# Attention loop restructured from half-pair steps to whole head pairs, with background work paced by a new quota and the attT slots reduced

A Trainium2 kernel in Tile, reviewed for correctness before it was run.

## The reference

~~~python
import numpy as np
import jax
import jax.numpy as jnp
def _softmax(x, axis=-1):
    return jax.nn.softmax(x, axis=axis)
def _gelu(x):
    return jax.nn.gelu(x, approximate=True)
def _silu(x):
    return jax.nn.silu(x)
def _sigmoid(x):
    return jax.nn.sigmoid(x)
def _layernorm(x, axis=-1, eps=1e-5):
    m = jnp.mean(x, axis=axis, keepdims=True)
    v = jnp.var(x, axis=axis, keepdims=True)
    return (x - m) / jnp.sqrt(v + eps)
def _scatter_add(tgt, idx, src, axis=0):
    return tgt.at[idx].add(src)
def _segment_sum(src, seg, n):
    return jax.ops.segment_sum(src, seg, n)
kernel_name = 'mk_adj_resnorm_d2_adj_512_b98d68'
def setup_inputs(seed: int = 0):
    np.random.seed(seed)
    _w = jnp.asarray
    def _rec_inputs():
        import jax
        import jax.numpy as jnp
        _gk = jax.random.key(seed)
        x = -0.0002928 + 1 * jax.random.normal(jax.random.fold_in(_gk, 1), (32, 512, 512), jnp.float32)
        _a = jax.random.bernoulli(jax.random.fold_in(_gk, 2), 0.0625, (512, 512))
        _a = jnp.logical_or(_a, jnp.swapaxes(_a, -1, -2))
        _a = jnp.logical_or(_a, jnp.eye(512, dtype=bool))
        _af = _a.astype(jnp.float32)
        adj = _af
        return x, adj
    x, adj = _rec_inputs()
    def _L0_gnn_setup():
        import jax, jax.numpy as jnp
        import numpy as np
        B, N, D = (4, 2048, 512)
        H, HD = (8, 64)
        key = jax.random.key(seed)
        ks = jax.random.split(key, 6)
        x = jax.random.normal(ks[0], (B, N, D), dtype=jnp.float32)
        adj = (jax.random.uniform(ks[1], (N, N)) < 0.1).astype(jnp.float32)
        adj = jnp.maximum(adj, jnp.eye(N, dtype=jnp.float32))
        s = 0.02
        Wq = jax.random.normal(ks[2], (D, H * HD), dtype=jnp.float32) * s
        Wk = jax.random.normal(ks[3], (D, H * HD), dtype=jnp.float32) * s
        Wv = jax.random.normal(ks[4], (D, H * HD), dtype=jnp.float32) * s
        bq = jnp.zeros((H * HD,), dtype=jnp.float32)
        bk = jnp.zeros((H * HD,), dtype=jnp.float32)
        bv = jnp.zeros((H * HD,), dtype=jnp.float32)
        return {'x': x, 'adj': adj, 'Wq': Wq, 'bq': bq, 'Wk': Wk, 'bk': bk, 'Wv': Wv, 'bv': bv}
    _L0_gnn_all = _L0_gnn_setup()
    _L0_gnn_in = {k: v for k, v in _L0_gnn_all.items() if k in ('Wq', 'bq', 'Wk', 'bk', 'Wv', 'bv', )}
    del _L0_gnn_all
    def _L1_gnn_setup():
        import jax, jax.numpy as jnp
        import numpy as np
        B, N, D, O = (8, 4096, 512, 512)
        key = jax.random.key(seed)
        k1, k2, k3, k4 = jax.random.split(key, 4)
        x = jax.random.normal(k1, (B, N, D), dtype=jnp.float32)
        adj = jax.random.uniform(k2, (N, N), dtype=jnp.float32)
        weight = jax.random.normal(k3, (D, O), dtype=jnp.float32) * 0.02
        bias = jax.random.normal(k4, (O,), dtype=jnp.float32) * 0.02
        return {'x': x, 'adj': adj, 'weight': weight, 'bias': bias}
    _L1_gnn_all = _L1_gnn_setup()
    _L1_gnn_in = {k: v for k, v in _L1_gnn_all.items() if k in ('weight', 'bias', )}
    del _L1_gnn_all
    return {
        "x": x,
        "adj": adj,
        "L0_gnn_Wq": _L0_gnn_in["Wq"],
        "L0_gnn_bq": _L0_gnn_in["bq"],
        "L0_gnn_Wk": _L0_gnn_in["Wk"],
        "L0_gnn_bk": _L0_gnn_in["bk"],
        "L0_gnn_Wv": _L0_gnn_in["Wv"],
        "L0_gnn_bv": _L0_gnn_in["bv"],
        "L1_gnn_weight": _L1_gnn_in["weight"],
        "L1_gnn_bias": _L1_gnn_in["bias"],
    }
def reference(x, adj, L0_gnn_Wq, L0_gnn_bq, L0_gnn_Wk, L0_gnn_bk, L0_gnn_Wv, L0_gnn_bv, L1_gnn_weight, L1_gnn_bias):
    import jax
    import jax.numpy as jnp
    def _L0_gnn_ref(x, adj, Wq, bq, Wk, bk, Wv, bv):
        import jax, jax.numpy as jnp
        import numpy as np
        B, N, D = (4, 2048, 512)
        H, HD = (8, 64)
        b, n, _ = x.shape
        q = (x @ Wq + bq).reshape(b, n, H, HD)
        k = (x @ Wk + bk).reshape(b, n, H, HD)
        v = (x @ Wv + bv).reshape(b, n, H, HD)
        scores = jnp.einsum('bihd,bjhd->bhij', q, k) / jnp.sqrt(jnp.float32(HD))
        mask = jnp.where(adj == 0, jnp.float32(-1000000000.0), jnp.float32(0.0))
        scores = scores + mask[None, None, :, :]
        weights = jax.nn.softmax(scores, axis=-1)
        out = jnp.einsum('bhij,bjhd->bihd', weights, v)
        return out.reshape(b, n, H * HD)
    def _L1_gnn_ref(x, adj, weight, bias):
        import jax, jax.numpy as jnp
        import numpy as np
        B, N, D, O = (8, 4096, 512, 512)
        y = jnp.einsum('nm,bmd->bnd', adj, x)
        out = jnp.einsum('bnd,do->bno', y, weight) + bias
        return out
    x = _layernorm(x + _L0_gnn_ref(x, adj, L0_gnn_Wq, L0_gnn_bq, L0_gnn_Wk, L0_gnn_bk, L0_gnn_Wv, L0_gnn_bv), axis=-1)
    x = _layernorm(x + _L1_gnn_ref(x, adj, L1_gnn_weight, L1_gnn_bias), axis=-1)
    return x
~~~

## The kernel before

This version passed the check below.

~~~python
from contextlib import ExitStack
import concourse.bass as bass
import concourse.tile as tile
from concourse import mybir
from concourse.masks import make_identity
from concourse._compat import with_exitstack
FP = mybir.dt.float32
FR = mybir.dt.float32r
I32 = mybir.dt.int32
U8 = mybir.dt.uint8
AF = mybir.ActivationFunctionType
ALU = mybir.AluOpType
AX = mybir.AxisListType
EPS = 1e-5
NEG = -1.0e9
P = 128
HD = 64
GROUP = 4
BOUND = 1.0e20
def load_row(nc, pool, v, name):
    t = pool.tile([P, v.shape[0]], FP, name=name)
    nc.sync.dma_start(t, bass.AP(tensor=v.tensor, offset=v.offset, ap=[[0, P], [1, v.shape[0]]]))
    return t
def load_col(nc, pool, v, name):
    t = pool.tile([P, v.shape[0] // P], FP, name=name)
    nc.sync.dma_start(t, v.rearrange("(c p) -> p c", p=P))
    return t
def load_weight(pool, w, name, queue):
    t = pool.tile([P, w.shape[0] // P, w.shape[1]], FP, name=name)
    queue.dma_start(t, w.rearrange("(c p) f -> p c f", p=P))
    return t
@with_exitstack
def general_kernel(ctx: ExitStack, tc, x, adj, Wq, bq, Wk, bk, Wv, bv, W1, b1, out):
    nc = tc.nc
    B, N, D = x.shape
    H = Wq.shape[1] // HD
    NB, DB = N // P, D // P
    root = float(HD) ** 0.5
    consts = ctx.enter_context(tc.tile_pool(name="g_consts", bufs=1))
    work = ctx.enter_context(tc.tile_pool(name="g_work", bufs=1))
    psum = ctx.enter_context(tc.tile_pool(name="g_psum", bufs=1, space=bass.MemoryType.PSUM))
    ident = consts.tile([P, P], FP, name="g_ident")
    make_identity(nc, ident)
    eps = consts.tile([P, 1], FP, name="g_eps")
    nc.gpsimd.memset(eps, EPS)
    wq = load_weight(consts, Wq, "g_wq", nc.scalar)
    wk = load_weight(consts, Wk, "g_wk", nc.sync)
    wv = load_weight(consts, Wv, "g_wv", nc.scalar)
    w1 = load_weight(consts, W1, "g_w1", nc.scalar)
    bq_c = load_col(nc, consts, bq, "g_bq")
    bk_c = load_col(nc, consts, bk, "g_bk")
    bv_r = load_row(nc, consts, bv, "g_bv")
    b1_r = load_row(nc, consts, b1, "g_b1")
    adj_s = consts.tile([P, NB, N], FP, name="g_adj")
    nc.sync.dma_start(adj_s, adj.rearrange("(c p) m -> p c m", p=P))
    mask = consts.tile([P, NB, N], FP, name="g_mask")
    nc.vector.tensor_scalar(mask, adj_s, 0.0, NEG * root, op0=ALU.is_equal, op1=ALU.mult)
    def transpose(dst, src):
        for c in range(NB):
            pt = psum.tile([P, NB, P], FP, name="g_pt")
            for m in range(NB):
                nc.tensor.transpose(pt[:, m, :], src[:, c, m * P:(m + 1) * P], ident)
            nc.vector.tensor_copy(dst[:, :, c * P:(c + 1) * P], pt)
    def product(dst, left, right, bias=None, col=None):
        for r in range(NB):
            pm = psum.tile([P, N], FP, name="g_pm")
            for d in range(DB):
                nc.tensor.matmul(pm, left[:, d, r * P:(r + 1) * P], right[:, d, :],
                                 start=(d == 0), stop=(d == DB - 1))
            if bias is not None:
                nc.vector.tensor_add(dst[:, r, :], pm, bias)
            elif col is not None:
                nc.vector.tensor_scalar(dst[:, r, :], pm, col[:, r:r + 1], None, op0=ALU.add)
            else:
                nc.vector.tensor_copy(dst[:, r, :], pm)
    def norm(rows):
        stat = work.tile([P, NB, 2], FP, name="g_stat")
        for c in range(NB):
            st = work.tile([P, nc.vector.BN_STATS_DIM], FP, name="g_bnst")
            nc.vector.bn_stats(st, rows[:, c, :])
            nc.vector.bn_aggr(stat[:, c, :], st)
        rstd = work.tile([P, NB], FP, name="g_rstd")
        nc.scalar.activation(rstd, stat[:, :, 1], AF.Sqrt, bias=eps)
        nc.vector.reciprocal(rstd, rstd)
        for c in range(NB):
            nc.vector.tensor_scalar(rows[:, c, :], rows[:, c, :], stat[:, c, 0:1], rstd[:, c:c + 1],
                                    op0=ALU.subtract, op1=ALU.mult)
    adjT = consts.tile([P, NB, N], FP, name="g_adjT")
    transpose(adjT, adj_s)
    with tc.For_i(0, B, 1) as b:
        rows = work.tile([P, NB, D], FP, name="g_x")
        nc.sync.dma_start(rows, x[bass.ds(b, 1)].rearrange("o (c p) d -> p (o c) d", p=P))
        flip = work.tile([P, NB, N], FP, name="g_flip")
        transpose(flip, rows)
        q = work.tile([P, NB, N], FP, name="g_q")
        k = work.tile([P, NB, N], FP, name="g_k")
        v = work.tile([P, NB, D], FP, name="g_v")
        product(q, wq, flip, col=bq_c)
        product(k, wk, flip, col=bk_c)
        product(v, flip, wv, bias=bv_r)
        for c in range(NB):
            for h in range(H):
                lanes, hp = slice((h % 2) * HD, (h % 2 + 1) * HD), h // 2
                ps = psum.tile([P, N], FP, name="g_ps")
                nc.tensor.matmul(ps, q[lanes, hp, c * P:(c + 1) * P], k[lanes, hp, :], start=True, stop=True)
                neg = work.tile([P, N], FP, name="g_neg")
                nmax = work.tile([P, 1], FP, name="g_nmax")
                total = work.tile([P, 1], FP, name="g_sum")
                nc.vector.tensor_tensor_reduce(neg, ps, mask[:, c, :], scale=-1.0 / root, scalar=3.0e38,
                                               op0=ALU.add, op1=ALU.min, accum_out=nmax)
                e = work.tile([P, 1, N], FP, name="g_e")
                nc.scalar.activation(e[:, 0, :], neg, AF.Exp, bias=nmax, scale=-1.0, accum_out=total)
                pt = psum.tile([P, NB, P], FP, name="g_pt")
                for j in range(NB):
                    nc.tensor.transpose(pt[:, j, :], e[:, 0, j * P:(j + 1) * P], ident)
                et = work.tile([P, NB, P], FP, name="g_et")
                nc.vector.tensor_copy(et, pt)
                po = psum.tile([P, HD], FP, name="g_po")
                for j in range(NB):
                    nc.tensor.matmul(po, et[:, j, :], v[:, j, h * HD:(h + 1) * HD],
                                     start=(j == 0), stop=(j == NB - 1))
                nc.vector.reciprocal(total, total)
                att = work.tile([P, HD], FP, name="g_att")
                nc.vector.tensor_scalar(att, po, total, None, op0=ALU.mult)
                row = rows[:, c, h * HD:(h + 1) * HD]
                nc.vector.tensor_add(row, row, att)
        norm(rows)
        y = work.tile([P, NB, N], FP, name="g_flip")
        product(y, rows, adjT)
        for c in range(NB):
            nc.vector.tensor_add(rows[:, c, :], rows[:, c, :], b1_r)
        z = work.tile([P, NB, D], FP, name="g_v")
        product(z, y, w1)
        nc.vector.tensor_add(rows, rows, z)
        norm(rows)
        nc.sync.dma_start(out[bass.ds(b, 1)].rearrange("o (c p) d -> p (o c) d", p=P), rows)
def gnn_resnorm_kernel(tc, *args):
    nc = tc.nc
    with tc.tile_pool(name="verdict", bufs=1) as keep:
        verdict = keep.tile([1, 1], I32, name="verdict")
        fast_kernel(tc, verdict, *args)
        amiss = nc.values_load(verdict[0:1, 0:1], min_val=0, max_val=1,
                               skip_runtime_bounds_check_because="it is a comparison's result, 0 or 1")
        with tc.If(amiss > 0):
            general_kernel(tc, *args)
@with_exitstack
def fast_kernel(ctx: ExitStack, tc, verdict, x, adj, Wq, bq, Wk, bk, Wv, bv, W1, b1, out):
    nc = tc.nc
    B, N, D = x.shape
    H = Wq.shape[1] // HD
    HP = H // 2
    NB = N // P
    DB = D // P
    assert N == 512 and D == 512 and H * HD == D
    root = float(HD) ** 0.5
    consts = ctx.enter_context(tc.tile_pool(name="consts", bufs=1))
    work = ctx.enter_context(tc.tile_pool(name="work", bufs=2))
    psum = ctx.enter_context(tc.tile_pool(name="psum", bufs=1, space=bass.MemoryType.PSUM))
    ctx.enter_context(tc.manual_schedule())
    def bank(*shape):
        return psum.tile([P, *shape], FP, name="bank", tag="bank", bufs=3)
    X = {}
    def load(b, by_block=False):
        X[b] = work.tile([P, NB, D], FP, name="xs", bufs=4)
        if by_block:
            for c in range(NB):
                nc.sync.dma_start(X[b][:, c, :], x[b, c * P:(c + 1) * P, :])
        else:
            nc.sync.dma_start(X[b], x[b].rearrange("(c p) d -> p c d", p=P))
    load(0, by_block=True)
    wq = load_weight(consts, Wq, "wq", nc.sync)
    wk = load_weight(consts, Wk, "wk", nc.sync)
    bq_c = load_col(nc, consts, bq, "bq_c")
    bk_c = load_col(nc, consts, bk, "bk_c")
    adj_s = work.tile([P, NB, N], FP, name="yT", bufs=1)
    nc.sync.dma_start(adj_s, adj.rearrange("(c p) m -> p c m", p=P))
    wv = load_weight(consts, Wv, "wv", nc.sync)
    bv_r = load_row(nc, consts, bv, "bv_r")
    for b in range(1, min(3, B)):
        load(b)
    w1 = load_weight(consts, W1, "w1", nc.sync)
    b1_r = load_row(nc, consts, b1, "b1_r")
    ident = consts.tile([P, P], FP, name="ident")
    make_identity(nc, ident)
    ones = consts.tile([P, P // GROUP], FP, name="ones")
    nc.gpsimd.memset(ones, 1.0)
    eps = consts.tile([P, 1], FP, name="eps")
    nc.gpsimd.memset(eps, EPS)
    sums = consts.tile([P, B * (H // GROUP)], FP, name="sums")
    inverses = consts.tile([P, NB, GROUP], FP, name="inverses")
    nc.gpsimd.memset(inverses, 0.0)
    adjT = consts.tile([P, NB, N], FR, name="adjT")
    inexact = consts.tile([P, NB], FP, name="inexact")
    edge = consts.tile([P, NB, N], U8, name="edge")
    def adjacency(c):
        pt = bank(NB, P)
        for m in range(NB):
            nc.tensor.transpose(pt[:, m, :], adj_s[:, c, m * P:(m + 1) * P], ident)
        block = adjT[:, :, c * P:(c + 1) * P]
        nc.vector.tensor_copy(block, pt)
        cut = work.tile([P, NB, P], FP, name="attT", bufs=3)
        nc.vector.tensor_tensor(cut, pt, block.bitcast(FP), op=ALU.not_equal)
        nc.vector.tensor_reduce(inexact[:, c:c + 1], cut, axis=AX.XY, op=ALU.add)
        nc.vector.tensor_scalar(edge[:, :, c * P:(c + 1) * P], pt, 0.0, None, op0=ALU.not_equal)
    XT, QT, KT, V = {}, {}, {}, {}
    def x_transpose(b, c):
        if c == 0:
            XT[b] = work.tile([P, DB, N], FP, name="xT", bufs=1)
        pt = bank(DB, P)
        for d in range(DB):
            nc.tensor.transpose(pt[:, d, :], X[b][:, c, d * P:(d + 1) * P], ident)
        nc.scalar.activation(XT[b][:, :, c * P:(c + 1) * P], pt, AF.Copy)
    def project_qk(b, hp, which):
        w, bias, store, name = (wq, bq_c, QT, "qT") if which == 0 else (wk, bk_c, KT, "kT")
        if hp == 0:
            store[b] = work.tile([P, HP, N], FP, name=name)
        pm = bank(N)
        for d in range(DB):
            nc.tensor.matmul(pm, w[:, d, hp * P:(hp + 1) * P], XT[b][:, d, :],
                             start=(d == 0), stop=(d == DB - 1))
        if which == 0:
            nc.scalar.activation(store[b][:, hp, :], pm, AF.Identity, bias=bias[:, hp:hp + 1])
        else:
            nc.vector.tensor_scalar(store[b][:, hp, :], pm, bias[:, hp:hp + 1], None, op0=ALU.add)
    def project_v(b, c):
        if c == 0:
            V[b] = work.tile([P, NB, D], FP, name="v")
        pm = bank(D)
        for d in range(DB):
            nc.tensor.matmul(pm, XT[b][:, d, c * P:(c + 1) * P], wv[:, d, :],
                             start=(d == 0), stop=(d == DB - 1))
        nc.vector.tensor_add(V[b][:, c, :], pm, bv_r)
    def flips(b):
        return [(x_transpose, b, c) for c in range(NB)] if b < B else []
    def projections(b):
        if b >= B:
            return []
        units = [(project_qk, b, hp, w) for hp in range(HP) for w in range(2)]
        return units + [(project_v, b, c) for c in range(NB)]
    STAT, HIGH, LOW = {}, {}, {}
    def statistics(b, which, c):
        if b + which not in STAT:
            STAT[b + which] = work.tile([P, 2 * NB, 2], FP, name="stat", bufs=3)
        st = work.tile([P, nc.vector.BN_STATS_DIM], FP, name="bnst")
        nc.vector.bn_stats(st, X[b][:, c, :])
        nc.vector.bn_aggr(STAT[b + which][:, which * NB + c, :], st)
    def normalise(t, slots):
        lo, hi = slots[0], slots[-1] + 1
        rstd = work.tile([P, 2 * NB], FP, name="rstd")
        nc.scalar.activation(rstd[:, lo:hi], STAT[t][:, lo:hi, 1], AF.Sqrt, bias=eps)
        nc.vector.reciprocal(rstd[:, lo:hi], rstd[:, lo:hi])
        for slot in slots:
            row = X[t - slot // NB][:, slot % NB, :]
            nc.vector.tensor_scalar(row, row, STAT[t][:, slot, 0:1], rstd[:, slot:slot + 1],
                                    op0=ALU.subtract, op1=ALU.mult)
    def split(b):
        high = HIGH[b] = work.tile([P, NB, D], FR, name="high", bufs=1)
        low = LOW[b] = work.tile([P, NB, D], FR, name="low", bufs=1)
        nc.scalar.activation(high, X[b], AF.Copy)
        nc.vector.tensor_sub(low, X[b], high.bitcast(FP))
    def store(b, blocks=None):
        for c in blocks or ():
            nc.sync.dma_start(out[b, c * P:(c + 1) * P, :], X[b][:, c, :])
        if blocks is None:
            nc.sync.dma_start(out[b].rearrange("(c p) d -> p c d", p=P), X[b])
    YT = {}
    def aggregate(b, d):
        if d == 0:
            YT[b] = work.tile([P, DB, N], FP, name="yT", bufs=1)
        pm = bank(N)
        for part in (LOW[b], HIGH[b]):
            for m in range(NB):
                nc.tensor.matmul(pm, part[:, m, d * P:(d + 1) * P], adjT[:, m, :],
                                 start=(part is LOW[b] and m == 0), stop=(part is HIGH[b] and m == NB - 1))
        nc.scalar.activation(YT[b][:, d, :], pm, AF.Copy)
        if d == DB - 1:
            for c in range(NB):
                nc.gpsimd.tensor_add(X[b][:, c, :], X[b][:, c, :], b1_r)
    def convolve(b, c):
        pm = bank(D)
        for d in range(DB):
            nc.tensor.matmul(pm, YT[b][:, d, c * P:(c + 1) * P], w1[:, d, :],
                             start=(d == 0), stop=(d == DB - 1))
        nc.vector.tensor_add(X[b][:, c, :], pm, X[b][:, c, :])
        statistics(b, 1, c)
    def aggregation(b):
        return [(aggregate, b, d) for d in range(DB)] if b >= 0 else []
    def convolution(b):
        return [(convolve, b, c) for c in range(NB)] if b >= 0 else []
    E, ES, PO, AT, TOTAL, INVERSE = {}, {}, {}, {}, {}, {}
    def scores(b, hp, half):
        for j in (2 * half, 2 * half + 1):
            ps = psum.tile([P, 2, N], FP, name="ps", bufs=2)
            for s in range(2):
                lanes = slice(s * HD, (s + 1) * HD)
                nc.tensor.matmul(ps[:, s, :], KT[b][lanes, hp, j * P:(j + 1) * P], QT[b][lanes, hp, :],
                                 start=True, stop=True)
            e = E[b, hp, j] = work.tile([P, 2, N], FP, name="e", bufs=6)
            nc.scalar.activation(e, ps, AF.Exp, scale=1.0 / root)
            nc.vector.tensor_mul(e, e, edge[:, j, None, :].to_broadcast([P, 2, N]))
            if j == 1:
                ES[b, hp] = work.tile([P, 2, N], FP, name="es", bufs=3)
                nc.gpsimd.tensor_add(ES[b, hp], E[b, hp, 0], e)
            elif j > 1:
                nc.gpsimd.tensor_add(ES[b, hp], ES[b, hp], e)
    def attend(b, hp, half):
        if half == 0:
            PO[b, hp] = psum.tile([P, N], FP, name="po", bufs=1)
        po = PO[b, hp]
        for j in (2 * half, 2 * half + 1):
            e = E.pop((b, hp, j))
            for s in range(2):
                h = 2 * hp + s
                nc.tensor.matmul(po[s * HD:(s + 1) * HD, :], V[b][:, j, h * HD:(h + 1) * HD], e[:, s, :],
                                 start=(j == 0), stop=(j == NB - 1))
        if half == 1:
            AT[b, hp] = work.tile([P, N], FP, name="attT", bufs=3)
            nc.scalar.activation(AT[b, hp], po, AF.Copy)
    def add_up(b, g):
        width = P // GROUP
        pm = bank(N)
        for h in range(GROUP):
            es = ES[b, (g * GROUP + h) // 2][:, h % 2, :]
            nc.tensor.matmul(pm[h * width:(h + 1) * width, :], ones, es, start=True, stop=True,
                             tile_position=(0, h * width))
        for hp in range(g * GROUP // 2, (g + 1) * GROUP // 2):
            ES.pop((b, hp))
        total = TOTAL[b, g] = work.tile([P, N], FP, name="total", bufs=1)
        at = b * (H // GROUP) + g
        nc.scalar.activation(total, pm, AF.Copy, accum_out=sums[:, at:at + 1])
    def invert(b, g):
        total = TOTAL.pop((b, g))
        pt = bank(NB, GROUP, P // GROUP)
        for c in range(NB):
            nc.tensor.transpose(pt[:, c, :, :], total[:, c * P:(c + 1) * P], ident)
        inverse = INVERSE[b, g] = work.tile([P, NB, GROUP], FP, name="inverse")
        nc.vector.reciprocal(inverse, pt[:, :, :, 0])
        nc.gpsimd.tensor_add(inverses, inverses, inverse)
    def residual(b, hp):
        at = AT.pop((b, hp))
        pt = bank(NB, 2, HD)
        for c in range(NB):
            nc.tensor.transpose(pt[:, c, :, :], at[:, c * P:(c + 1) * P], ident)
        first = 2 * hp % GROUP
        inverse = INVERSE[b, 2 * hp // GROUP][:, :, first:first + 2]
        nc.vector.tensor_mul(pt, pt, inverse[:, :, :, None].to_broadcast([P, NB, 2, HD]))
        cols = X[b][:, :, hp * P:(hp + 1) * P]
        nc.vector.tensor_add(cols, pt.rearrange("p c s d -> p c (s d)"), cols)
        if hp == HP - 1:
            for c in range(NB):
                statistics(b, 0, c)
    def judge():
        seen = consts.tile([P, 3], FP, name="seen")
        nc.vector.tensor_reduce(seen[:, 0:1], sums, axis=AX.X, op=ALU.add)
        nc.vector.tensor_reduce(seen[:, 1:2], inverses, axis=AX.XY, op=ALU.add)
        nc.vector.tensor_reduce(seen[:, 2:3], inexact, axis=AX.X, op=ALU.add)
        well = consts.tile([P, 3], FP, name="well")
        nc.vector.tensor_scalar(well[:, 0:2], seen[:, 0:2], BOUND, None, op0=ALU.is_le)
        nc.vector.tensor_scalar(well[:, 2:3], seen[:, 2:3], 0.0, None, op0=ALU.is_equal)
        nc.vector.tensor_mul(well[:, 0:1], well[:, 0:1], well[:, 1:2])
        nc.vector.tensor_mul(well[:, 0:1], well[:, 0:1], well[:, 2:3])
        pm = bank(N)
        nc.tensor.matmul(pm[0:1, 0:1], well[:, 0:1], ones[:, 0:1], start=True, stop=True)
        nc.vector.tensor_scalar(verdict, pm[0:1, 0:1], P - 0.5, None, op0=ALU.is_lt)
    def run(units):
        for unit in units:
            unit[0](*unit[1:])
    first = projections(0)
    run(flips(0) + first[:4])
    for c in range(NB):
        adjacency(c)
        run(first[4 + 2 * c:6 + 2 * c])
    run(flips(1))
    per_batch = 2 * HP
    steps = [(b, hp, half) for b in range(B) for hp in range(HP) for half in range(2)]
    scores(*steps[0])
    for i, (b, hp, half) in enumerate(steps):
        at = i % per_batch
        last = b == B - 1
        if at == 0:
            units = [(u, 1.0) for u in projections(b + 1)]
            gather, turn = aggregation(b - 1), flips(b + 2)
            for k in range(NB):
                units += [(u, 0.6) for u in gather[k:k + 1]] + [(u, 0.15) for u in turn[k:k + 1]]
            if not last:
                units += [(u, 1.0) for u in convolution(b - 1)]
            begin = 2.0 if last else 0.0
            share = sum(w for _, w in units) / (per_batch - begin)
            done = 0.0
        if at == 3 and b > 0 and b + 2 < B:
            load(b + 2)
        def work_until(part):
            nonlocal done
            while units and done < share * (at + part - begin) - 0.01:
                unit, w = units.pop(0)
                run([unit])
                done += w
        group = (b, hp // 2 - 1) if hp >= 2 else (b - 1, H // GROUP - 1)
        ended = hp % 2 == 0 and group[0] >= 0
        if i + 1 < len(steps):
            scores(*steps[i + 1])
        work_until(0.4)
        attend(b, hp, half)
        if ended and half == 0:
            add_up(*group)
        if ended and half == 1:
            residual(group[0], 2 * group[1])
        work_until(1.0)
        if ended and half == 0:
            invert(*group)
        if ended and half == 1:
            residual(group[0], 2 * group[1] + 1)
            if group[1] > 0:
                t = group[0]
                normalise(t, range(2 * NB if t > 0 else NB))
                split(t)
                if t > 0:
                    store(t - 1)
    t = B - 1
    rest = convolution(t - 1)
    add_up(t, 1)
    run(rest[:2])
    invert(t, 1)
    residual(t, 2)
    residual(t, 3)
    run(rest[2:])
    normalise(t, range(NB))
    split(t)
    if t > 0:
        normalise(t, range(NB, 2 * NB))
        store(t - 1)
    judge()
    run(aggregation(t))
    for c in range(NB):
        convolve(t, c)
        normalise(t + 1, [NB + c])
        store(t, [c])
_INS = ["x", "adj", "L0_gnn_Wq", "L0_gnn_bq", "L0_gnn_Wk", "L0_gnn_bk", "L0_gnn_Wv", "L0_gnn_bv",
        "L1_gnn_weight", "L1_gnn_bias"]
def kernel(**inputs):
    import numpy as np
    import concourse.bacc as bacc
    from concourse.bass_utils import run_bass_kernel_spmd
    nc = bacc.Bacc("TRN2", target_bir_lowering=False, num_devices=1)
    arrays, args = {}, []
    for name in _INS:
        a = np.ascontiguousarray(inputs[name])
        arrays[f"in_{name}_dram"] = a
        args.append(nc.dram_tensor(f"in_{name}_dram", a.shape, mybir.dt.from_np(a.dtype), kind="ExternalInput").ap())
    shape = arrays["in_x_dram"].shape
    args.append(nc.dram_tensor("out_dram", shape, FP, kind="ExternalOutput").ap())
    with tile.TileContext(nc) as tc:
        gnn_resnorm_kernel(tc, *args)
    r = run_bass_kernel_spmd(nc, [arrays], core_ids=[0])
    return r.results[0]["out_dram"]
~~~

## The change

The main loop now takes one trip per head pair. It issues half of the next pair's scores, attends the current pair whole, adds up a finished group of four heads, then issues the other half of the next scores. Projections, aggregation, transposes and convolution of neighbouring batches are spread over the trips by a quota on `done`, and each group's inverse and residual, except those of the very last group, which follow the loop, now fall in the trip that finishes the group. Since a pair's attention is turned back sooner, `attT` needs two slots in place of three, and `po` no longer outlives its function.

~~~diff
--- before.py
+++ after.py
@@ -197,9 +197,9 @@
         for m in range(NB):
             nc.tensor.transpose(pt[:, m, :], adj_s[:, c, m * P:(m + 1) * P], ident)
         block = adjT[:, :, c * P:(c + 1) * P]
         nc.vector.tensor_copy(block, pt)
-        cut = work.tile([P, NB, P], FP, name="attT", bufs=3)
+        cut = work.tile([P, NB, P], FP, name="attT")
         nc.vector.tensor_tensor(cut, pt, block.bitcast(FP), op=ALU.not_equal)
         nc.vector.tensor_reduce(inexact[:, c:c + 1], cut, axis=AX.XY, op=ALU.add)
         nc.vector.tensor_scalar(edge[:, :, c * P:(c + 1) * P], pt, 0.0, None, op0=ALU.not_equal)
     XT, QT, KT, V = {}, {}, {}, {}
@@ -286,9 +286,9 @@
     def aggregation(b):
         return [(aggregate, b, d) for d in range(DB)] if b >= 0 else []
     def convolution(b):
         return [(convolve, b, c) for c in range(NB)] if b >= 0 else []
-    E, ES, PO, AT, TOTAL, INVERSE = {}, {}, {}, {}, {}, {}
+    E, ES, AT, TOTAL, INVERSE = {}, {}, {}, {}, {}
     def scores(b, hp, half):
         for j in (2 * half, 2 * half + 1):
             ps = psum.tile([P, 2, N], FP, name="ps", bufs=2)
             for s in range(2):
@@ -302,21 +302,18 @@
                 ES[b, hp] = work.tile([P, 2, N], FP, name="es", bufs=3)
                 nc.gpsimd.tensor_add(ES[b, hp], E[b, hp, 0], e)
             elif j > 1:
                 nc.gpsimd.tensor_add(ES[b, hp], ES[b, hp], e)
-    def attend(b, hp, half):
-        if half == 0:
-            PO[b, hp] = psum.tile([P, N], FP, name="po", bufs=1)
-        po = PO[b, hp]
-        for j in (2 * half, 2 * half + 1):
+    def attend(b, hp):
+        po = psum.tile([P, N], FP, name="po", bufs=1)
+        for j in range(NB):
             e = E.pop((b, hp, j))
             for s in range(2):
                 h = 2 * hp + s
                 nc.tensor.matmul(po[s * HD:(s + 1) * HD, :], V[b][:, j, h * HD:(h + 1) * HD], e[:, s, :],
                                  start=(j == 0), stop=(j == NB - 1))
-        if half == 1:
-            AT[b, hp] = work.tile([P, N], FP, name="attT", bufs=3)
-            nc.scalar.activation(AT[b, hp], po, AF.Copy)
+        AT[b, hp] = work.tile([P, N], FP, name="attT")
+        nc.scalar.activation(AT[b, hp], po, AF.Copy)
     def add_up(b, g):
         width = P // GROUP
         pm = bank(N)
         for h in range(GROUP):
@@ -369,69 +366,68 @@
     run(flips(0) + first[:4])
     for c in range(NB):
         adjacency(c)
         run(first[4 + 2 * c:6 + 2 * c])
+    pairs = [(b, hp) for b in range(B) for hp in range(HP)]
+    scores(*pairs[0], 0)
     run(flips(1))
-    per_batch = 2 * HP
-    steps = [(b, hp, half) for b in range(B) for hp in range(HP) for half in range(2)]
-    scores(*steps[0])
-    for i, (b, hp, half) in enumerate(steps):
-        at = i % per_batch
-        last = b == B - 1
-        if at == 0:
+    scores(*pairs[0], 1)
+    for i, (b, hp) in enumerate(pairs):
+        if hp == 0:
             units = [(u, 1.0) for u in projections(b + 1)]
             gather, turn = aggregation(b - 1), flips(b + 2)
             for k in range(NB):
                 units += [(u, 0.6) for u in gather[k:k + 1]] + [(u, 0.15) for u in turn[k:k + 1]]
-            if not last:
+            if b < B - 1:
                 units += [(u, 1.0) for u in convolution(b - 1)]
-            begin = 2.0 if last else 0.0
-            share = sum(w for _, w in units) / (per_batch - begin)
+            whole = sum(w for _, w in units)
             done = 0.0
-        if at == 3 and b > 0 and b + 2 < B:
+        if hp == 1 and b > 0 and b + 2 < B:
             load(b + 2)
         def work_until(part):
             nonlocal done
-            while units and done < share * (at + part - begin) - 0.01:
+            begin = whole * hp / HP + (0.25 if hp % 2 else 0.0)
+            end = whole * (hp + 1) / HP + (0.0 if hp % 2 else 0.25)
+            while units and done < begin + (end - begin) * part - 0.3:
                 unit, w = units.pop(0)
                 run([unit])
                 done += w
-        group = (b, hp // 2 - 1) if hp >= 2 else (b - 1, H // GROUP - 1)
-        ended = hp % 2 == 0 and group[0] >= 0
-        if i + 1 < len(steps):
-            scores(*steps[i + 1])
-        work_until(0.4)
-        attend(b, hp, half)
-        if ended and half == 0:
-            add_up(*group)
-        if ended and half == 1:
-            residual(group[0], 2 * group[1])
+        after = pairs[i + 1] if i + 1 < len(pairs) else None
+        if after:
+            scores(*after, 0)
+        attend(b, hp)
+        if hp % 2:
+            add_up(b, hp // 2)
+        if after:
+            scores(*after, 1)
+        else:
+            break
+        if hp % 2:
+            work_until(0.35)
+            invert(b, hp // 2)
+            work_until(0.6)
+            residual(b, hp - 1)
+            residual(b, hp)
         work_until(1.0)
-        if ended and half == 0:
-            invert(*group)
-        if ended and half == 1:
-            residual(group[0], 2 * group[1] + 1)
-            if group[1] > 0:
-                t = group[0]
-                normalise(t, range(2 * NB if t > 0 else NB))
-                split(t)
-                if t > 0:
-                    store(t - 1)
+        if hp == HP - 1:
+            normalise(b, range(2 * NB if b > 0 else NB))
+            split(b)
+            if b > 0:
+                store(b - 1)
     t = B - 1
     rest = convolution(t - 1)
-    add_up(t, 1)
     run(rest[:2])
     invert(t, 1)
     residual(t, 2)
     residual(t, 3)
-    run(rest[2:])
     normalise(t, range(NB))
     split(t)
+    run(rest[2:])
     if t > 0:
         normalise(t, range(NB, 2 * NB))
         store(t - 1)
+    run(aggregation(t))
     judge()
-    run(aggregation(t))
     for c in range(NB):
         convolve(t, c)
         normalise(t + 1, [NB + c])
         store(t, [c])
~~~

## The check

The check is the build for the chip, then a run in the instruction-level simulator with its race detector on. The run must end, and the outputs must be finite and agree with the reference within bounds. The ways it can end:

A. it passes
B. a data race: two accesses to the same memory (SBUF, PSUM or DRAM) that nothing orders, a PSUM bank conflict among them
C. a semaphore race: a wait that different increments can meet, or an increment or clear that is not ordered with a wait and can change what the wait sees
D. deadlock or hang: instructions wait on each other for ever, whether the build finds the cycle, the simulator stops, or the run times out
E. NaN or inf turns up in an output or on the way
F. wrong values: finite, but they differ from the reference by more than the check allows
G. a read of memory that was never written or still holds another tile's data, or an access out of bounds
H. the build refuses the kernel: no space, an operand or instruction that the hardware rules do not allow, or a check of the builder such as low-precision accumulation
I. the chip stops the program with an error

## The review, before the run

**Slots, in program order (`manual_schedule`).**
- `e`, bufs=6: four tiles of the current pair plus two from `scores(*after, 0)` make six. `attend(b, hp)` frees four before `scores(*after, 1)` takes two. Safe, with none spare.
- `es`, bufs=3: on an odd `hp`, two tiles of the group and the next pair's are live. `add_up` frees two in that trip. Safe.
- `attT`, now 2: both tiles of a group are read by `residual(b, hp - 1)` and `residual(b, hp)` before the next `attend`. The four `cut` tiles die at once. Safe.
- `total`, bufs=1: `invert` follows `add_up` before the next `add_up`, across the final `break` too. Safe.
- `xs`, bufs=4: `load(b + 2)` takes the slot of `X[b-2]`, stored at the end of batch b-1. Safe.
- `qT`, `kT` and `v` have two generations. `xT` is reallocated only after all twelve projections of the previous holder. Safe.

**PSUM.** Three `bank` tiles, two `ps` of two banks each and one `po` make eight. The two heads in `po` start on partitions 0 and 64. The Trainium skill's page "PSUM — Partial Sum Buffer" says that a starting matmul clears bits only in the quadrants it writes, so the interleaved groups do not disturb each other. The next `po` waits for the copy to `AT`. No race or bank conflict found.

**Deadlock, build, names.** No tile is used after its slot's next holder is first written. `nonlocal done`, the shorter dictionary tuple and the `scores` arguments are consistent. SBUF use falls.

**The quota.** This deserves the least trust. `work_until` stops at `done < begin + (end - begin) * part - 0.3`, and the next batch overwrites `units`. At `hp == 3`, `end` equals `whole`, so the last threshold of a batch is `whole - 0.3`. Everything is issued only if the last unit weighs more than 0.3.

- Middle batches end in a convolution of weight 1.0, so `done` before it is `whole - 1.0` and it runs.
- Batch 0 has no aggregation or convolution. Its units are twelve projections (12.0) and then `flips(2)`, four at 0.15. `whole` is 12.6 and the last threshold about 12.3.
  - The transposes begin at 12.0 and 12.15. A third, at 12.30, depends on rounding. The fourth would begin at 12.45 and cannot run.
  - At `hp == 0` of batch 1, `units = [...]` discards the remainder, so `x_transpose(2, 3)` is never issued.
  - Batch 1 starts with `project_qk(2, 0, 0)`, whose matmul reads `XT[b][:, d, :]` over all 512 columns. Columns 384 to 511 were never written in `XT[2]`. With `bufs=1` those bytes still hold `XT[1]`, and the simulator refuses such a read.
- The last batch has a second gap. Its units are four aggregations of 0.6, so `whole` is 2.4.
  - The trip with `hp == 3` breaks before any `work_until`. At `hp == 2` the threshold is 1.8 + 0.25 - 0.3 = 1.75.
  - `done` goes 0.6, 1.2, 1.8 and stops, so `aggregate(30, 3)` is dropped.
  - `convolve(30, 0)` would then read `YT[30][:, 3, :]` unwritten, and the `b1_r` addition under `d == DB - 1` is lost too.
  - No code after the loop drains `units`.

The old rule had a slack of 0.01, and its `begin = 2.0 if last` shift made the last batch finish its list. Both guarantees are gone.

**Numerics.** The exponent, mask, split and normalisation arithmetic is unchanged. `judge` only moves later and still precedes the read of the verdict.

The batch 2 projection comes first in execution. It involves stale bytes of an earlier tile, not NaN, and no wait hangs on the dropped unit. If the stale read were tolerated, wrong values would follow.

Chances: A 3%, B 2%, C 1%, D 3%, E 3%, F 5%, G 81%, H 2%, I 0%.

Forecast: G

## The result

The version read memory that it had not written, or went out of bounds.

~~~text
RuntimeError: Attempt to read data for sbuf tensor xT_607 (id: 77) accessed memory that's potentially conflicting with
  - xT_266 (line 208, id: 38)
~~~

## The repair

A later version passed the same check. Against the failing version:

~~~diff
--- before.py
+++ after.py
@@ -379,14 +379,14 @@
                 units += [(u, 0.6) for u in gather[k:k + 1]] + [(u, 0.15) for u in turn[k:k + 1]]
             if b < B - 1:
                 units += [(u, 1.0) for u in convolution(b - 1)]
-            whole = sum(w for _, w in units)
+            share = sum(w for _, w in units) / (HP if b < B - 1 else HP - 1)
             done = 0.0
         if hp == 1 and b > 0 and b + 2 < B:
             load(b + 2)
         def work_until(part):
             nonlocal done
-            begin = whole * hp / HP + (0.25 if hp % 2 else 0.0)
-            end = whole * (hp + 1) / HP + (0.0 if hp % 2 else 0.25)
+            begin = share * hp + (0.25 if hp % 2 else 0.0)
+            end = share * (hp + 1) + (0.0 if hp % 2 else 0.25)
             while units and done < begin + (end - begin) * part - 0.3:
                 unit, w = units.pop(0)
                 run([unit])
@@ -409,10 +409,12 @@
             residual(b, hp)
         work_until(1.0)
         if hp == HP - 1:
+            run([u for u, _ in units])
             normalise(b, range(2 * NB if b > 0 else NB))
             split(b)
             if b > 0:
                 store(b - 1)
+    run([u for u, _ in units])
     t = B - 1
     rest = convolution(t - 1)
     run(rest[:2])
~~~

## Which parts matter

Each of these was run through the same check:

- only the part of the repair at lines 412 to 412 (from `normalise(b, range(2 * NB if b > 0 else NB))`) of the failing version: read memory that it had not written, or went out of bounds ("RuntimeError: Attempt to read data for sbuf tensor yT_13435 (id: 1465) accessed memory that's potentially conflicting with /   - yT_13218 (line 269, id: 1438)")
- only the part of the repair at lines 416 to 416 (from `t = B - 1`) of the failing version: read memory that it had not written, or went out of bounds, as before
- the repair without its part at lines 412 to 412 (from `normalise(b, range(2 * NB if b > 0 else NB))`) of the failing version: read memory that it had not written, or went out of bounds, as before
- the repair without its part at lines 416 to 416 (from `t = B - 1`) of the failing version: passed the check

## Why

**The fault.** The loop issues background work only while this test holds: `while units and done < begin + (end - begin) * part - 0.3:`. At `hp == 3`, `end` is `whole * 4 / 4`, so the last threshold of every batch but the last one is `whole - 0.3`. After that, `units = [(u, 1.0) for u in projections(b + 1)]` replaces the list at `hp == 0`. Whatever is still in it is never issued.

**Batch 0.**
- Its list is twelve projections of weight 1.0, then the four transposes of `flips(2)` at 0.15 each. `aggregation(-1)` and `convolution(-1)` are empty, so `whole` is 12.6.
- The last threshold is about 12.3. The transposes would start at 12.0, 12.15, 12.30 and 12.45. The first two run, the third hangs on rounding, and `x_transpose(2, 3)` cannot run.
- `xT` has `bufs=1`. `XT[2]` takes over the bytes of `XT[1]` but is written only in its first two or three column blocks.
- In batch 1, `project_qk(2, 0, 0)` reads `XT[b][:, d, :]`, all 512 columns. The rest still belongs to the earlier `xT` tile, which is what the message says of `xT_607` and `xT_266`.

**The last batch.** Its list is four aggregations of batch 30, `whole` = 2.4. The trip with `hp == 3` leaves at `break` before any `work_until`. The last threshold is at `hp == 2`: 1.2 + 0.85 - 0.3 = 1.75. `done` goes 0.6, 1.2, 1.8, so `aggregate(30, 3)` is dropped. `convolve` then reads a `YT[30]` whose last block was never written.

Middle batches lose nothing. Their list ends in a convolution of weight 1.0, which starts at 18.0 against a threshold of 18.7 (in batch 30, whose list has no transposes, at 17.4 against 18.1).

**The repair, as the runs decide.**
- The drain `run([u for u, _ in units])` before `normalise` is necessary. Alone, it moves the failure from `xT` to `yT`. The repair without it fails as before.
- The `share` lines cure the last batch. With `HP - 1` as divisor, `share` is 0.8 and the last threshold at `hp == 2` is 1.6 + 1.05 - 0.3 = 2.35, so the fourth aggregation starts at 1.8. For other batches `share * hp` equals the old `whole * hp / HP`, so these lines do nothing for batch 0.
- The drain after the loop is not needed. The repair without it passed, because the list is then already empty. Alone, it leaves the `xT` failure in place.

The `share` lines and the first drain together are enough. They issue the missing transposes and the missing aggregation, so they cure the fault and do not merely quiet the check. The two drains without `share` should also work, since `aggregate(30, 3)` would be issued before `rest = convolution(t - 1)`; not run.

The smaller `attT`, the local `po`, the reordered `scores` and the later `judge` have nothing to do with it. The repair leaves them all as they were and passes.

**Not settled.** The messages name no reading instruction and no loop trip; those come from the code. The `yT` run names no batch, and the last batch is the only one where the count leaves an aggregation over. Whether the third transpose of batch 0 was issued is unknown.

## On a chip

Yes, there would very likely be wrong values with no error: batch 2 would use leftovers of batch 1 in its last rows, and batch 30 would miss one block of `YT` and the addition of `b1_r`. The stale data is finite, so the comparisons in `judge` would not be expected to send the run to `general_kernel`. This rests on the code; no chip run is shown, and no skill page describes a chip check on which tile owns SBUF bytes.

## The review in hindsight

The review was right in letter, tile and cause. The deciding step was to work the quota with real weights at the ends of the batch range: "The fourth would begin at 12.45 and cannot run", followed by the note that `units = [...]` discards the remainder. It also counted out the dropped `aggregate(30, 3)`. The run with only the first drain then failed on a `yT` tile, as that count predicts.

There is one real slip. It says that the old "`begin = 2.0 if last` shift made the last batch finish its list". Without the shift, the old rule would still reach `share * 8 - 0.01`, which is `whole - 0.01`. The list finished because the slack was small and every step, the last included, called `work_until(1.0)`. The shift only delayed the start, until `split` of the preceding batch had been issued at the end of step 1. The forecast did not depend on this.

## What to carry to other kernels

When a loop issues deferred work by a running quota, compare the final threshold with the total weight for each different list, especially those of the first and last trips. A slack larger than the last units' weights, or a `break` before the final call, can drop work silently when the list is replaced or the loop ends. Check that nothing is left when the list is overwritten or the loop is left, and drain what remains before its results are read. One failing read can hide a second of the same kind: here the drain alone only moved the error from `xT` to `yT`.
